# A change to a kernel

A Trainium2 kernel in raw Bass. Each change is traced through the code before it is run; then its result is given, and at the end why.

## The inputs

The reference program's inputs, by name, type and shape:

~~~text
x: float32 [2, 128, 64, 64]
L0_conv_qkv_w: float32 [2, 384, 128]
L0_conv_qkv_b: float32 [2, 384]
L0_conv_rpb: float32 [2, 4, 13, 13]
L0_conv_proj_w: float32 [2, 128, 128]
L0_conv_proj_b: float32 [2, 128]
L0_conv_ln_g: float32 [128]
L0_conv_ln_b: float32 [128]
L1_conv_w_qkv: float32 [384, 128]
L1_conv_w_kernel: float32 [36, 96]
L1_conv_b_kernel: float32 [36]
L1_conv_w_proj: float32 [128, 128]
L1_conv_alpha: float32 []
L1_conv_beta: float32 []
L2_attn_Wq: float32 [128, 128]
L2_attn_bq: float32 [128]
L2_attn_Wk: float32 [128, 128]
L2_attn_bk: float32 [128]
L2_attn_Wv: float32 [128, 128]
L2_attn_bv: float32 [128]
L2_ffn_sigma: float32 [16]
L2_ffn_phi: float32 [4096, 16]
L2_ffn_M_u: float32 [4, 3, 128, 128]
L2_ffn_M_phi_plus: float32 [4, 16, 128, 128]
L2_ffn_M_phi_minus: float32 [4, 16, 128, 128]
L2_ffn_log_weights: float32 [4]
L2_ffn_gumbel: float32 [4]
L3_attn_Wq: float32 [128, 128]
L3_attn_Wk: float32 [128, 128]
L3_attn_Wv: float32 [128, 128]
L3_ffn_router_w: float32 [128, 8]
L3_ffn_router_b: float32 [8]
L3_ffn_expert_w: float32 [8, 128, 128]
L3_ffn_expert_b: float32 [8, 128]
~~~

## The kernel

This version passes the check below. Parts that the changes do not touch are left out, as marked.

~~~python
from contextlib import ExitStack, contextmanager
import numpy as np
import concourse.bass as bass
from concourse import mybir
F32 = mybir.dt.float32
F32R = mybir.dt.float32r
ALU = mybir.AluOpType
ACT = mybir.ActivationFunctionType
AX = mybir.AxisListType
ds = bass.ds
B, C, H, W = 2, 128, 64, 64
L = H * W
# ... lines 13 to 16 left out
HEADS, HD = 4, 32
# ... lines 18 to 126 left out
def na_keys_values(nc, T, K_img, w, layer, b):
    Y = T["Y"]
    with ExitStack() as ctx:
# ... lines 130 to 135 left out
        with S.block() as block:
# ... lines 137 to 153 left out
            def _(e):
                for n in range(2 * NCH):
                    u, g = divmod(n, 2)
# ... lines 157 to 190 left out
def na_attend(nc, T, K_img, w, bias, layer, b):
# ... lines 192 to 195 left out
    NT = 2 * CT
    NU = NT * HEADS
    scale = -float(HD) ** -0.5
    with ExitStack() as ctx:
# ... lines 200 to 202 left out
        q_masked = sb("na_qm", [128, HEADS, 128])
        q_high, q_low = ([sb(f"na_q{p}{i}", [128, HEADS, 128], F32R) for i in range(2)] for p in "hl")
        s_sb = [sb(f"na_s{i}", [128, NKEY]) for i in range(2)]
        p_sb = [sb(f"na_p{i}", [128, NKEY]) for i in range(2)]
        pt_sb = [sb(f"na_pt{i}", [128, 3 * 128]) for i in range(2)]
        nmax = sb("na_nmax", [128, 2])
        rsum = sb("na_rsum", [128, NT, HEADS])
        rinv = sb("na_rinv", [128, NT, HEADS])
        o_sb = [sb(f"na_o{i}", [128, 128]) for i in range(2)]
        ot_sb = [sb(f"na_ot{i}", [128, 128]) for i in range(2)]
        psQ = pb("na_psQ", [128, CH])
        psS = [pb(f"na_psS{i}", [128, CH]) for i in range(2)]
        psT = [pb(f"na_psT{i}", [128, CH]) for i in range(2)]
        psO = [pb(f"na_psO{i}", [128, CH]) for i in range(2)]
        psF = pb("na_psF", [128, CH])
        S = Stage(nc, ctx, [("v_loaded", 2 * CT), "q_in_psum", "q_copied", "q_rounded", "q_masked",
                            "q_split", "s_in_psum", "s_biased",
                            "p_done", "pt_in_psum", "pt_copied", "o_in_psum", "rinv_done", "o_scaled",
                            "ot_in_psum", "ot_copied", "proj_in_psum", "y_written"])
        with S.block() as block:
            @block.vector
            def _(e):
                for i in range(2):
                    e.memset(psT[i][:, :], 0.0)
        def body(rows):
            with S.block() as block:
                @block.sync
                def _(e):
                    for t in range(NT):
                        _, k0, _ = rows[t // CT]
                        c0 = COLSTART[t % CT]
                        for j, (n, off) in enumerate(zip(KROWS, (0, 5, 10))):
                            e.dma_start(v_in[0:n * RC, t, j, :], Vrows[ds(b * H + (k0 + off), n), c0:c0 + RC, :])\
                                .then_inc(S["v_loaded"][t], 16)
                    for t in range(NT):
                        e.wait_ge(S["v_loaded"][t], 16 * 3)
                @block.tensor
                def _(e):
                    def queries(t):
                        q0 = b * H + rows[t // CT][0]
                        if t >= 1:
                            e.wait_ge(S["q_copied"], t)
                        for g in range(2):
                            mm = e.matmul(psQ[:, g * 128:(g + 1) * 128], w["q"][g][:, :],
                                          Yrows[:, ds(q0, QR), (t % CT) * QC:(t % CT + 1) * QC], start=True, stop=True)
                        mm.then_inc(S["q_in_psum"], 1)
                    def scores(n):
                        t, h = divmod(n, HEADS)
                        k0, c0 = rows[t // CT][1], COLSTART[t % CT]
                        e.wait_ge(S["q_split"], t + 1)
                        if n >= 2:
                            e.wait_ge(S["s_biased"], n - 1)
                        keys = Krows[h // 2][:, ds(k0, RR), c0:c0 + RC]
                        e.matmul(psS[n % 2][:, 0:NKEY], q_low[t % 2][:, h, :], keys, start=True, stop=False)
                        e.matmul(psS[n % 2][:, 0:NKEY], q_high[t % 2][:, h, :], keys, start=False, stop=True)\
                            .then_inc(S["s_in_psum"], 1)
                    def transposes(n):
                        e.wait_ge(S["p_done"], n + 1)
                        if n >= 2:
                            e.wait_ge(S["pt_copied"], n - 1)
                        for j in range(3):
                            k = KROWS[j] * RC
                            tr = e.transpose(psT[n % 2][0:k, j * 128:(j + 1) * 128],
                                             p_sb[n % 2][:, KOFF[j]:KOFF[j] + k], T["ident"][:, :])
                        tr.then_inc(S["pt_in_psum"], 1)
                    def values(n):
                        t, h = divmod(n, HEADS)
                        e.wait_ge(S["pt_copied"], n + 1)
                        if h == 0:
                            e.wait_ge(S["v_loaded"][t], 16 * 3)
                            if t >= 2:
                                e.wait_ge(S["o_scaled"], t - 1)
                        for j in range(3):
                            k = KROWS[j] * RC
                            mm = e.matmul(psO[t % 2][:, h * 128:(h + 1) * 128],
                                          pt_sb[n % 2][0:k, j * 128:(j + 1) * 128], v_in[0:k, t, j, :],
                                          start=(j == 0), stop=(j == 2))
                        mm.then_inc(S["o_in_psum"], 1)
                    def turn_output(t):
                        e.wait_ge(S["o_scaled"], t + 1)
                        if t >= 1:
                            e.wait_ge(S["y_written"], t)
                        e.transpose(psF[:, 0:128], o_sb[t % 2][:, :], T["ident"][:, :]).then_inc(S["ot_in_psum"], 1)
                    def project(t):
# ... lines 287 to 308 stand in the diff
                spread_out = lambda q: q[:, :, :].unsqueeze(2).to_broadcast([128, 2, 2, 128])
                mask = T["headmask"][:, :].rearrange("p (g h) -> p g h", g=2).unsqueeze(3).to_broadcast([128, 2, 2, 128])
                @block.gpsimd
                def _(e):
                    for t in range(NT):
                        e.wait_ge(S["q_copied"], t + 1)
                        if t >= 2:
                            e.wait_ge(S["s_in_psum"], HEADS * (t - 1))
                        e.tensor_tensor(per_head(q_high[t % 2]), spread_out(q_sb[t % 2]), mask, ALU.mult)\
                            .then_inc(S["q_rounded"], 1)
                        e.wait_ge(S["q_rounded"], t + 1)
                        e.wait_ge(S["q_masked"], t + 1)
                        e.tensor_tensor(q_low[t % 2][:, :, :], q_masked[:, :, :], q_high[t % 2][:, :, :], ALU.subtract)\
                            .then_inc(S["q_split"], 1)
                @block.vector
                def _(e):
                    def normalise(t):
                        e.wait_ge(S["p_done"], HEADS * (t + 1))
                        e.reciprocal(rinv[:, t, :], rsum[:, t, :]).then_inc(S["rinv_done"], 1)
                        e.wait_ge(S["rinv_done"], t + 1)
                        e.wait_ge(S["o_in_psum"], HEADS * (t + 1))
                        if t >= 2:
                            e.wait_ge(S["ot_in_psum"], t - 1)
                        own = bass.AP(psO[t % 2], 0, [[CH, 128], [128 + HD, HEADS], [1, HD]])
                        e.tensor_tensor(o_sb[t % 2][:, :].rearrange("p (h d) -> p h d", h=HEADS), own,
                                        rinv[:, t, :].unsqueeze(2).to_broadcast([128, HEADS, HD]), ALU.mult)\
                            .then_inc(S["o_scaled"], 1)
                    def mask_queries(t):
                        e.wait_ge(S["q_copied"], t + 1)
                        if t >= 1:
# ... lines 339 to 348 stand in the diff
                        if n >= 2:
                            e.wait_ge(S["p_done"], n - 1)
# ... lines 351 to 357 stand in the diff
                def _(e):
                    def queries(t):
                        e.wait_ge(S["q_in_psum"], t + 1)
                        if t >= 2:
                            e.wait_ge(S["q_split"], t - 1)
                        for g in range(2):
                            op = e.activation(q_sb[t % 2][:, g, :], psQ[:, g * 128:(g + 1) * 128], ACT.Identity,
                                              bias=w["bq"][:, g:g + 1], scale=scale)
                        op.then_inc(S["q_copied"], 1)
                    def copy_turned(n):
                        e.wait_ge(S["pt_in_psum"], n + 1)
                        if n >= 2:
                            e.wait_ge(S["o_in_psum"], n - 1)
                        e.activation(pt_sb[n % 2][:, :], psT[n % 2][:, 0:3 * 128], ACT.Copy).then_inc(S["pt_copied"], 1)
                    def copy_output(t):
                        e.wait_ge(S["ot_in_psum"], t + 1)
                        if t >= 2:
                            e.wait_ge(S["proj_in_psum"], t - 1)
                        e.activation(ot_sb[t % 2][:, :], psF[:, 0:128], ACT.Copy).then_inc(S["ot_copied"], 1)
                    def write(t):
                        e.wait_ge(S["proj_in_psum"], t + 1)
                        q0 = b * H + rows[t // CT][0]
# ... lines 380 to 402 stand in the diff
        body([(0, 0, 0), (H - QR, H - RR, 2)])
        with nc.Fori(0, (H // QR - 2) // 2) as r:
            q0 = r * (2 * QR) + QR
            body([(q0, q0 - KW // 2, 1), (q0 + QR, q0 + (QR - KW // 2), 1)])
def neighbourhood_attention(nc, T):
    for layer in range(2):
        with ExitStack() as ctx:
            sb, _ = allocator(nc, ctx, f"_{layer}")
            K_img = [sb(f"na_K{g}", [128, L], F32R) for g in range(2)]
            bias = sb("na_bias", [128, 9, HEADS, NKEY])
            w = {k: sb("na_w" + k, [128, 128]) for k in "vp"}
            for k in "qk":
                w[k] = [sb(f"na_w{k}{g}", [128, 128]) for g in range(2)]
            w["bv"] = sb("na_bv", [128, 128])
            for k, n in (("bq", 2), ("bk", 2), ("bp", 1)):
                w[k] = sb("na_" + k, [128, n])
            T["headmask"] = sb("na_headmask", [128, HEADS])
            msk = sb("na_msk", [128, 9, NKEY])
            S = Stage(nc, ctx, ["w_loaded", "bias_loaded", "bq_done"])
            with S.block() as block:
                @block.sync
                def _(e):
                    loads = [(w[k][:, :], T["na_w"][layer, 2 + i, :, :]) for i, k in enumerate("vp")]
                    loads += [(w[k][g][:, :], T["na_wqk"][layer, i, g, :, :]) for i, k in enumerate("qk") for g in range(2)]
                    loads += [(w[k][:, :], T["na_bqk"][layer, i, :, :]) for i, k in enumerate(("bq", "bk"))]
                    loads += [(w["bv"][:, :], T["na_b"][layer, 2, :].partition_broadcast(128)),
                              (w["bp"][:, :], T["na_b"][layer, 3, :].unsqueeze(1)),
                              (T["headmask"][:, :], T["c_headmask"])]
                    for dst, src in loads:
                        e.dma_start(dst, src).then_inc(S["w_loaded"], 16)
                    e.wait_ge(S["w_loaded"], 16 * len(loads))
                @block.scalar
                def _(e):
                    e.dma_start(msk[:, :, :], T["c_namask"]).then_inc(S["bias_loaded"], 16)
                    for k in range(9):
                        e.dma_start(bias[:, k, :, :], T["na_bias"][layer, k, :, :, :]).then_inc(S["bias_loaded"], 16)
                    e.wait_ge(S["bias_loaded"], 160)
                @block.vector
                def _(e):
                    e.wait_ge(S["w_loaded"], 176)
                    e.tensor_scalar(w["bq"][:, :], w["bq"][:, :], -float(HD) ** -0.5, None, ALU.mult)
                    e.wait_ge(S["bias_loaded"], 160)
                    for h in range(HEADS):
                        e.tensor_tensor(bias[:, :, h, :], msk[:, :, :], bias[:, :, h, :], ALU.subtract)
            with nc.Fori(0, B) as b:
                na_keys_values(nc, T, K_img, w, layer, b)
                na_attend(nc, T, K_img, w, bias, layer, b)
def layer_norm_tokens(nc, T, src, dst, tag, affine=None):
    X, U = T["X"], 4
    with ExitStack() as ctx:
        sb, pb = allocator(nc, ctx, "_" + tag)
        x_in = [sb(f"ln_x{u}", [128, CH]) for u in range(U)]
        stats = sb("ln_stats", [128, U, TPC, 6])
        mv = sb("ln_mv", [128, U, TPC, 2])
        sd = sb("ln_sd", [128, U, TPC])
        rstd = sb("ln_rstd", [128, U, TPC])
        z = [sb(f"ln_z{i}", [128, TPC, 128]) for i in range(2)]
        zg = [sb(f"ln_zg{i}", [128, CH]) for i in range(2)] if affine else None
        psA = [pb(f"ln_psA{i}", [128, TPC, 128]) for i in range(3)]
        psB = [pb(f"ln_psB{i}", [128, CH]) for i in range(2)]
        S = Stage(nc, ctx, ["x_staged", "xt_in_psum", "stats_done", "aggr_done", "sd_done", "rstd_done",
                            "z_done", "zt_in_psum", "z_out", "added"])
        def skewed(first, second):
            first(0)
            for u in range(U):
                if u + 1 < U:
                    first(u + 1)
                second(u)
        with nc.Fori(0, B) as b, nc.Fori(0, NCH // U) as half:
            at = lambda u: ds(b * L + half * (U * CH) + u * CH, CH)
            with S.block() as block:
                if affine:
                    @block.gpsimd
                    def _(e):
                        for u in range(U):
                            e.wait_ge(S["z_out"], u + 1)
                            e.tensor_tensor(X[:, at(u)], X[:, at(u)], zg[u % 2][:, :], ALU.add).then_inc(S["added"], 1)
                @block.tensor
                def _(e):
                    def to_tokens(u):
# ... lines 483 to 545 left out
def conv_attention(nc, T):
    X, Y = T["X"], T["Y"]
    KH = K2 * HEADS
    with ExitStack() as ctx:
# ... lines 550 to 615 left out
        mx, sm, ri = (sb(n, [128, TPC, HEADS]) for n in ("c3_mx", "c3_sm", "c3_ri"))
# ... lines 617 to 632 left out
        with nc.Fori(0, B) as b, nc.Fori(0, NCH // U) as half:
            with S.block() as block:
# ... lines 635 to 639 left out
                def multiply(e, at, ks, bufs, sem, used_before):
                    u, i = divmod(at, K2)
# ... lines 642 to 668 left out
                def _(e):
# ... lines 670 to 712 left out
                    def project(u):
                        e.wait_ge(S["acc_done"], (K2 - 1) * (u + 1))
                        if u >= 1:
                            e.wait_ge(S["x_added"], u)
                        e.matmul(psP[:, :], wproj[:, :], acc[u % 2][:, :], start=True, stop=True)\
                            .then_inc(S["proj_in_psum3"], 1)
# ... lines 719 to 721 left out
                    for u in range(U):
# ... lines 723 to 726 left out
                        project(u)
                @block.vector
                def _(e):
                    def soften(u):
# ... lines 731 to 734 left out
                        e.tensor_reduce(mx[:, :, :], lt.rearrange("p s (k h) -> p s h k", h=HEADS), AX.X, ALU.max)\
                            .then_inc(S["max_done"], 1)
                        e.wait_ge(S["max_done"], u + 1)
                        e.tensor_tensor(ex[:, :, :].rearrange("p s (k h) -> p s k h", h=HEADS),
                                        lt.rearrange("p s (k h) -> p s k h", h=HEADS),
                                        mx[:, :, :].unsqueeze(2).to_broadcast([128, TPC, K2, HEADS]), ALU.subtract)\
                            .then_inc(S["sub_done"], 1)
                        e.wait_ge(S["exp_done"], u + 1)
                        e.tensor_reduce(sm[:, :, :], ex[:, :, :].rearrange("p s (k h) -> p s h k", h=HEADS), AX.X, ALU.add)\
# ... lines 744 to 751 left out
                        e.tensor_tensor(attn[u % 2][:, :, 0:KH].rearrange("p s (k h) -> p s k h", h=HEADS),
                                        ex[:, :, :].rearrange("p s (k h) -> p s k h", h=HEADS),
                                        ri[:, :, :].unsqueeze(2).to_broadcast([128, TPC, K2, HEADS]), ALU.mult)\
# ... lines 755 to 762 left out
                    def weigh(u):
                        for k in range(K2):
# ... lines 765 to 767 left out
                            if n >= 3:
                                up, kp = divmod(n - 3, K2)
# ... lines 770 to 785 left out
                def _(e):
# ... lines 787 to 791 left out
                    def exponentials(u):
                        e.wait_ge(S["sub_done"], u + 1)
                        e.activation(ex[:, :, :], ex[:, :, :], ACT.Exp).then_inc(S["exp_done"], 1)
# ... lines 795 to 802 left out
                    exponentials(0)
                    for u in range(U):
# ... lines 805 to 807 left out
                        if u + 1 < U:
                            exponentials(u + 1)
# ... lines 810 to 977 left out
def spectral_inputs(nc, T, G):
    PC = 2048
    with ExitStack() as ctx:
# ... lines 981 to 990 left out
        with S.block() as block:
# ... lines 992 to 1018 left out
            def _(e):
                e.wait_ge(S["phi_loaded"], 32)
                for n in range(8 + NP * 4):
# ... lines 1022 to 1027 left out
                    else:
                        b, c = divmod(n - 8, NP * 2)
# ... lines 1030 to 1036 left out
            def _(e):
                for n in range(8 + NP * 4):
# ... lines 1039 to 1042 left out
                    else:
                        p, c = divmod(n - 8, 4)
# ... lines 1045 to 1049 left out
def spectral_slots(nc, T, G):
# ... lines 1051 to 1053 left out
    with ExitStack() as ctx:
# ... lines 1055 to 1084 left out
        def body(slot0, last):
            with S.block() as block:
# ... lines 1087 to 1121 left out
                def _(e):
                    for u in range(SPB):
                        e.wait_ge(S["u_split"], u + 1)
                        for kc in range(4):
                            for q in range(4):
                                b, pm = divmod(q, 2)
# ... lines 1128 to 1144 left out
                def v_part(part, n):
                    kc, q = divmod(n % NE, 4)
                    b, pm = divmod(q, 2)
# ... lines 1148 to 1180 left out
def spectral_inverse(nc, T):
    PC, NP = 2048, 8
    with ExitStack() as ctx:
# ... lines 1184 to 1189 left out
        with S.block() as block:
# ... lines 1191 to 1203 left out
            def _(e):
                e.dma_start(inv[:, :], T["c_inv"]).then_inc(S["inv_loaded"], 16)
                for n in range(0, 4 * NP, 2):
                    e.wait_ge(S["i_in_psum"], n + 1)
                    p, c = divmod(n, 4)
# ... lines 1209 to 1212 left out
            def _(e):
                for n in range(1, 4 * NP, 2):
                    e.wait_ge(S["i_in_psum"], n + 1)
                    p, c = divmod(n, 4)
# ... lines 1217 to 1220 left out
            def _(e):
                e.wait_ge(S["inv_loaded"], 16)
                for n in range(4 * NP):
                    p, c = divmod(n, 4)
# ... lines 1225 to 1306 left out
def causal_attention(nc, T):
    X, Y = T["X"], T["Y"]
    NT = L // 128
    scale = float(C) ** -0.5
    with ExitStack() as ctx:
# ... lines 1312 to 1335 left out
        with nc.Fori(0, B) as b:
# ... lines 1337 to 1371 left out
            with S.block() as block:
# ... lines 1373 to 1379 left out
                def _(e):
                    def scores(i):
                        for c in range(i // TPC + 1):
                            n = first[i] + c
                            if n >= 3:
                                e.wait_ge(S["s_copied"], n - 2)
                            e.matmul(psS[n % 3][:, 0:width(i, c)], q_all[:, i * 128:(i + 1) * 128],
                                     k_all[:, c * CH:c * CH + width(i, c)], start=True, stop=True).then_inc(S["s_in_psum_c"], 1)
# ... lines 1388 to 1412 left out
                    scores(0)
                    for i in range(NT):
                        if i + 1 < NT:
                            scores(i + 1)
# ... lines 1417 to 1471 left out
                def _(e):
                    def exponentials(i):
                        e.wait_ge(S["nmax_done"], i + 1)
                        row = s_sb[i % 2][:, 0:(i + 1) * 128]
                        e.activation(row, row, ACT.Exp, bias=nm[:, i:i + 1], accum_out=rs[:, i:i + 1]).then_inc(S["p_done_c"], 1)
                    exponentials(0)
                    for i in range(NT):
# ... lines 1479 to 1486 left out
                        if i + 1 < NT:
                            exponentials(i + 1)
def experts(nc, T):
    X, Y = T["X"], T["Y"]
    NT = 8
    DV = 4
    with ExitStack() as ctx:
# ... lines 1494 to 1523 left out
        with nc.Fori(0, B) as b, nc.Fori(0, L // (NT * 128)) as part:
            base = b * L + part * (NT * 128)
            with S.block() as block:
                @block.tensor
                def _(e):
# ... lines 1529 to 1547 left out
                    def combine(t):
                        h, j = divmod(t, TPC)
# ... lines 1550 to 1696 left out
def _constants():
# ... lines 1698 to 1700 left out
    c = {
# ... lines 1702 to 1704 left out
        "c_headmask": (p[:, None] // HD % 2 == np.arange(HEADS)[None, :] % 2).astype(f),
# ... lines 1706 to 1708 left out
    for k in range(K2):
        hsum[k, p, k * HEADS + p // HD] = 1.0
# ... lines 1711 to 1742 left out
def _lay_out(i):
# ... lines 1744 to 1753 left out
    rpb = f("L0_conv_rpb").reshape(2, HEADS, (2 * KW - 1) ** 2)
# ... lines 1755 to 1757 left out
    wk = f("L1_conv_w_kernel").reshape(HEADS, K2, 3 * C // HEADS)
    col = np.zeros((3 * C, 128), np.float32)
    ch = np.arange(3 * C)
    for k in range(K2):
        col[ch, k * HEADS + ch // 96] = wk[ch // 96, k, ch % 96]
    a["c3_wker"] = t(col.reshape(3, C, 128).transpose(1, 0, 2))
    bk = np.zeros((128, 1), np.float32)
    bk[:K2 * HEADS, 0] = f("L1_conv_b_kernel").reshape(HEADS, K2).T.reshape(-1)
# ... lines 1766 to 1800 left out
~~~

## The check

Each version is built for the chip and then run in the instruction-level simulator with its race detector on. The run must end, and the outputs must be finite and agree with the reference within bounds. A version can fail by a data race, a semaphore race, a deadlock, NaN or inf, wrong values, a read of memory that it has not written, or a refusal by the build. The simulator fills memory that was never written with NaN and refuses most reads of bytes that still belong to an earlier tile.

## Change 1, to the kernel above

~~~diff
--- before.py
+++ after.py
@@ -287,22 +287,25 @@
                         e.wait_ge(S["ot_copied"], t + 1)
                         e.matmul(psF[:, 128:256], w["p"][:, :], ot_sb[t % 2][:, :], start=True, stop=True)\
                             .then_inc(S["proj_in_psum"], 1)
-                    queries(0)
-                    scores(0)
+                    for t in range(2):
+                        queries(t)
+                    for n in range(2):
+                        scores(n)
                     for n in range(NU):
                         t, h = divmod(n, HEADS)
-                        if h == 0 and t + 1 < NT:
-                            queries(t + 1)
-                        if n + 1 < NU:
-                            scores(n + 1)
                         transposes(n)
+                        if n + 2 < NU:
+                            scores(n + 2)
                         if n >= 1:
                             values(n - 1)
-                        if t >= 1 and h == 2:
+                        if h == 1 and t >= 2:
+                            project(t - 2)
+                        if h == 2 and t + 2 < NT:
+                            queries(t + 2)
+                        if h == 3 and t >= 1:
                             turn_output(t - 1)
-                        if t >= 1 and h == 3:
-                            project(t - 1)
                     values(NU - 1)
+                    project(NT - 2)
                     turn_output(NT - 1)
                     project(NT - 1)
                 per_head = lambda q: q[:, :, :].rearrange("p (g h) q -> p g h q", g=2)
@@ -339,10 +342,11 @@
                             e.wait_ge(S["q_split"], t)
                         e.tensor_tensor(per_head(q_masked), spread_out(q_sb[t % 2]), mask, ALU.mult)\
                             .then_inc(S["q_masked"], 1)
-                    mask_queries(0)
+                    for t in range(2):
+                        mask_queries(t)
                     for n in range(NU):
                         t, h = divmod(n, HEADS)
-                        if h == 1 and t + 1 < NT:
+                        if h == 1 and t >= 1 and t + 1 < NT:
                             mask_queries(t + 1)
                         kind = 3 * rows[t // CT][2] + (0 if t % CT == 0 else 2 if t % CT == CT - 1 else 1)
                         e.wait_ge(S["s_in_psum"], n + 1)
@@ -351,7 +355,7 @@
                         e.tensor_tensor_reduce(out=s_sb[n % 2][:, :], in0=psS[n % 2][:, 0:NKEY],
                                                in1=bias[:, kind, h, :], scale=1.0, scalar=2 * BIG, op0=ALU.add,
                                                op1=ALU.min, accum_out=nmax[:, n % 2:n % 2 + 1]).then_inc(S["s_biased"], 1)
-                        if h == 1 and t >= 1:
+                        if h == 3 and t >= 1:
                             normalise(t - 1)
                     normalise(NT - 1)
                 @block.scalar
@@ -380,23 +384,28 @@
                         e.activation(Yrows[:, ds(q0, QR), (t % CT) * QC:(t % CT + 1) * QC],
                                      psF[:, 128:256].rearrange("p (r c) -> p r c", r=QR), ACT.Identity,
                                      bias=w["bp"][:, 0:1]).then_inc(S["y_written"], 1)
-                    queries(0)
-                    for n in range(NU):
+                    def exponentials(n):
                         t, h = divmod(n, HEADS)
-                        if h == 0 and t + 1 < NT:
-                            queries(t + 1)
                         e.wait_ge(S["s_biased"], n + 1)
                         if n >= 2:
                             e.wait_ge(S["pt_in_psum"], n - 1)
                         e.activation(p_sb[n % 2][:, :], s_sb[n % 2][:, :], ACT.Exp, scale=-1.0,
                                      bias=nmax[:, n % 2:n % 2 + 1], accum_out=rsum[:, t, h:h + 1]).then_inc(S["p_done"], 1)
-                        if n >= 1:
-                            copy_turned(n - 1)
-                        if t >= 1 and h == 3:
-                            copy_output(t - 1)
-                        if t >= 2 and h == 0:
+                    for t in range(2):
+                        queries(t)
+                    exponentials(0)
+                    for n in range(NU):
+                        t, h = divmod(n, HEADS)
+                        if n + 1 < NU:
+                            exponentials(n + 1)
+                        if h == 0 and t >= 2:
+                            copy_output(t - 2)
+                        copy_turned(n)
+                        if h == 2 and t >= 2:
                             write(t - 2)
-                    copy_turned(NU - 1)
+                        if h == 3 and t + 2 < NT:
+                            queries(t + 2)
+                    copy_output(NT - 2)
                     write(NT - 2)
                     copy_output(NT - 1)
                     write(NT - 1)
~~~

### Trace

1. The hunks, in order.
 - PE (tensor) loop: `queries(0..1)` and `scores(0..1)` run up front. In trip n, `scores(n + 2)` follows `transposes(n)`, then come `values(n - 1)`, `project(t - 2)` at h 1, `queries(t + 2)` at h 2 and `turn_output(t - 1)` at h 3. The tail gains `project(NT - 2)`. Banks: psQ, psS, psT, psO, psF.
 - Vector, first part: `mask_queries(0..1)` up front, later ones only for t >= 1 (`q_masked`, `q_sb`).
 - Vector, second part: `normalise(t - 1)` moves from h 1 to h 3 (psO, `o_sb`, `rinv`).
 - Scalar loop: `queries(0..1)` and `exponentials(0)` up front. Trip n runs `exponentials(n + 1)`, `copy_output(t - 2)` at h 0, `copy_turned(n)`, `write(t - 2)` at h 2, `queries(t + 2)` at h 3. The tail gains `copy_output(NT - 2)`.
 - No shape, buffer or semaphore name changes.

2. Coverage, with HEADS = 4. PE queries are 0 and 1, then t+2 up to NT-1. Scores are 0, 1, then n+2 up to NU-1. turn_output covers 0 to NT-2 in the loop and NT-1 after it. project covers 0 to NT-3, then NT-2 and NT-1. On scalar, exponentials cover 0 to NU-1, copy_turned 0 to NU-1, and copy_output and write 0 to NT-3 plus the two tail pairs. mask_queries gives 0, 1, then t+1 = 2 to NT-1. Each call occurs once and in rising order, so every count still means its index.

3. Start-up. PE `queries(1)` waits `q_copied` >= 1, which scalar `queries(0)` gives after `q_in_psum` 1. Scalar `queries(1)` waits `q_in_psum` 2. Vector `mask_queries(1)` waits `q_split` >= 1. Pool at t=0 needs `q_copied` 1 and `q_masked` 1, both given earlier, and no `s_in_psum`. Then `scores(0)` and `scores(1)` wait only on `q_split` 1. Scalar `exponentials(0)` waits `s_biased` 1. The start runs.

4. Does running scores two ahead overwrite psS? `scores(n + 2)` writes psS[n % 2] and waits `s_biased` >= (n+2)-1 = n+1, so the vector read of score n has completed. For n+2 = 2 the wait is 1. At that moment vector may read psS[(n+1) % 2], another bank. No two engines meet in one bank.

5. Do early queries clobber q_sb, q_high, q_low or q_masked?
 - psQ: PE `queries(t)` waits `q_copied` >= t, so scalar has read query t-1.
 - q_sb: scalar `queries(t)` for t >= 2 waits `q_split` >= t-1. Pool increments this after its wait on `q_masked`, so both readers of tile t-2 are done.
 - q_high and q_low: Pool waits `s_in_psum` >= 4(t-1), that is scores up to 4t-5, the last of tile t-2.
 - q_masked has one copy. `mask_queries(t)` waits `q_split` >= t, so Pool has read tile t-1.
 All of these waits are on counts and survive the move.

6. Is there a cycle around queries? Take t = 2. PE `queries(2)` is in trip 2 (t=0, h=2), after `transposes(2)`, `scores(4)` and `values(1)`. `scores(4)` needs `q_split` 2, from `mask_queries(1)` in the prologue. Scalar `queries(2)` is at the end of trip 3. `mask_queries(2)` is in vector trip 5, before bias 5, and waits `q_copied` 3 and `q_split` 2. Scalar reaches `queries(2)` before `exponentials(5)`, which is in trip 4, so vector is not waiting for something behind its own output: before `queries(2)`, scalar needs `s_biased` up to 5 (exponentials(4)), which is bias 4. `scores(8)` sits in PE trip 6 and needs `q_split` 3 from that mask; Pool needs `s_in_psum` >= 4, long past. In general, scalar `queries(t+1)` at trip 4t-1 needs bias up to 4t, and the mask precedes bias 4t+1. No cycle.

7. Exponentials one ahead: `exponentials(n + 1)` stands before `copy_turned(n)`. It waits `s_biased` n+2, from `scores(n+1)` in PE trip n-1, and `pt_in_psum` >= n, from `transposes(n-1)`, also trip n-1. Neither needs `copy_turned(n)`: `transposes(n-1)` waits `pt_copied` >= n-2, copy n-3. The bias n+1 waits `p_done` >= n, exponential n-1. p_sb[(n+1) % 2] was last read by transposes(n-1), which the wait covers; s_sb and nmax are covered by `p_done`.

8. `copy_turned(n)` waits `pt_in_psum` n+1 and `o_in_psum` >= n-1. values(n-2) is in PE trip n-1, after `scores(n+1)`, whose wait `s_biased` n is met. `transposes(n)` needs `p_done` n+1, from scalar trip n-1. Then `transposes(n)` writing psT[n % 2] waits `pt_copied` >= n-1, copy n-2. That bank is closed.

9. The psF chain, middle trip with t = 3 (n = 12 to 15).
 - `turn_output(1)` is in PE trip 11 and waits `o_scaled` 2 and `y_written` 1. `normalise(1)` is in vector trip 11 after bias 11 and needs `o_in_psum` 8, values(7), in PE trip 8. `write(0)` is in scalar trip 10 and needs `project(0)`, PE trip 9, which needs `copy_output(0)`, scalar trip 8, which needs `turn_output(0)`, PE trip 7.
 - `copy_output(1)` in scalar trip 12 stands after `exponentials(13)`, which needs `scores(13)`, PE trip 11, before `turn_output(1)`. `mask_queries(4)`, when it exists, precedes bias 13 and needs `queries(4)` from scalar trip 11.
 - `project(1)` in PE trip 13 waits `ot_copied` 2, `write(1)` in scalar trip 14 waits `proj_in_psum` 2, and `turn_output(2)` in PE trip 15 waits `y_written` 2.
 Could PE write psF while scalar reads it? `project` waits for the copy and `turn_output` waits for the write, so the accesses alternate. ot_sb is held by `proj_in_psum` >= t-1.

10. The later `normalise`: can it starve psO? values(4(t+1)) at PE trip 4t+5 waits `o_scaled` >= t, that is `normalise(t-1)` in vector trip 4t+3. That call needs `o_in_psum` 4t, values(4t-1) in PE trip 4t, earlier. Its `ot_in_psum` wait, t-2 for index t-1, is turn_output(t-3), long past. `p_done` 4t is past. Tile t uses the other psO bank meanwhile. o_sb reuse is under the same `ot_in_psum` wait. rsum and rinv have one column group per t.

11. Is Y read after being overwritten? `write(t)` replaces the tile region that only `queries(t)` reads within this body; `queries(t + 2)` reads other rows or columns. `write(t)` follows `queries(t)` through the whole semaphore chain. Lines that fill Krows and Vrows are left out, but this diff does not move them.

12. The tail. PE: `values(NU-1)` waits `pt_copied` NU, from scalar's last trip. `project(NT-2)` waits `ot_copied` NT-1, from `copy_output(NT-2)`, fed by `turn_output(NT-2)` in PE trip NU-1. `turn_output(NT-1)` waits `y_written` NT-1 from `write(NT-2)` and `o_scaled` NT from `normalise(NT-1)`, which needs `o_in_psum` NU. Scalar finishes with `copy_output(NT-1)` and `write(NT-1)`. It ends.

13. Operands: no engine or access pattern is new. Accumulation groups: the two score matmuls stay adjacent. `project` with `start=True` clears bits over psF's bank, as the Trainium skill's PSUM page describes, but data stays and nothing accumulates there. No completion is assumed from issue order across engines.

14. Weighing: no fault was found. The riskiest access is `scores(n + 2)` into psS[n % 2], closed by `e.wait_ge(S["s_biased"], n - 1)`. The riskiest ordering is `copy_output(t - 2)` behind `exponentials`, closed by PE issuing `scores(4t+1)` before `turn_output(t - 2)`. The forecast is a pass.

Verdict before the run: it passes the check (chance of passing: 94 in 100).

### Result

The version passed the check.

## Why change 1 passed

A near version deadlocked:

~~~text
DeadlockException: Deadlock detected!
simulate(): machine quiescent with 5 timeline(s) still parked — deadlock:
  Core 0: ACT waits for DVE, DVE waits for ACT.
  The program has branches, so an instruction said to be still to come may never run.
  Core 0: ACT is stuck at I-1515 (EventSemaphore, just before kernel.py:392): s_biased (Sem150) is 4 and must be >= 5. DVE I-19123 (ISA, kernel.py:355) adds 1 on each pass of its loop, and DVE is stuck in that loop at I-1342; 63 more instructions would add to it.
[cut]
~~~

From that version to this one:

~~~diff
--- before.py
+++ after.py
@@ -347,5 +347,5 @@
                     for n in range(NU):
                         t, h = divmod(n, HEADS)
-                        if h == 0 and t >= 1 and t + 1 < NT:
+                        if h == 1 and t >= 1 and t + 1 < NT:
                             mask_queries(t + 1)
                         kind = 3 * rows[t // CT][2] + (0 if t % CT == 0 else 2 if t % CT == CT - 1 else 1)
~~~

The deciding place is where `mask_queries(2)` stands on the vector queue.

That call waits `q_copied` >= 3. Scalar gives the third increment in `queries(2)`, issued at the end of its trip 3 by `if h == 3 and t + 2 < NT:`. In the same trip, ahead of it, stands `exponentials(n + 1)` = `exponentials(4)`, which waits `s_biased` >= 5, so bias 4 must already be done on vector.

With `if h == 1 and t >= 1 and t + 1 < NT:` the mask comes in vector trip 5, after bias 4. Scalar passes `exponentials(4)`, reaches `queries(2)`, and the mask is fed before bias 5. PE does not block this: its `queries(2)` stands in trip 2.

The near version has `h == 0`. There the mask comes in trip 4, before bias 4. Vector waits for `q_copied` 3, scalar for `s_biased` 5, and each increment stands behind the other engine's wait. The message shows this: "s_biased (Sem150) is 4 and must be >= 5", ACT and DVE waiting for each other. The cut text does not print DVE's semaphore, so `q_copied` is likely.

The deciding rule comes from the code and the message: a wait holds back everything later in its engine's stream.

On a chip. No chip run of this version is shown, and a pass in the simulator leaves that open.

The trace in hindsight. The forecast was right. Step 6 decided it: "the mask precedes bias 4t+1", while scalar "needs bias up to 4t" before `queries(t+1)`; the recount for t = 1 gives bias 4 against bias 5, a margin of one trip, which the near version removes. Step 14 ranks the psS write and `copy_output` as riskiest; the near run shows that the mask position, which that step does not name, deadlocks when moved one trip earlier. Step 11 rests partly on left-out lines, those that define the row views and fill the keys and values; the pass found no fault there in the simulator. The pass also agrees with the psF alternation of step 9 and the tail of step 12.

To carry over. When a software pipeline is deepened across engines, place each call that waits on another engine after the last result which that engine must consume before it can post the increment; count one middle trip on both queues, since one trip of shift here made a deadlock.
